# A change to a kernel

A Trainium2 kernel in Tile for eight cores. Each change is traced through the code before it is run; then its result is given, and at the end why.

## The inputs

From the reference program:

~~~python
kernel_name = 'mk_audio_tower_d1_tok_audfeat1024_r4_675259'
~~~

The reference program's inputs, by name, type and shape, before any split over the cores:

~~~text
x: bfloat16 [8, 750, 256]
L0_tok_W: bfloat16 [256, 768]
L0_tok_b: bfloat16 [256]
L0_attn_Wk: bfloat16 [256, 256]
L0_attn_Wq: bfloat16 [256, 256]
L0_attn_Wv: bfloat16 [256, 256]
L0_attn_Wp: bfloat16 [256, 256]
L0_attn_bp: bfloat16 [256]
L0_ffn_w1: bfloat16 [4, 256, 1024]
L0_ffn_b1: bfloat16 [4, 1024]
L0_ffn_w2: bfloat16 [4, 1024, 256]
L0_ffn_b2: bfloat16 [4, 256]
L0_ffn_wr: bfloat16 [256, 4]
L0_ffn_br: bfloat16 [4]
~~~

## The kernel

This version passes the check below.

~~~python
import numpy as np
import ml_dtypes
import concourse.bass as bass
import concourse.tile as tile
from concourse import mybir
from concourse.libnrt import PhysicalAddress, get_dma_mask_from_physical, logical_to_physical_core_id
BF = mybir.dt.bfloat16
F32 = mybir.dt.float32
ACT = mybir.ActivationFunctionType
ALU = mybir.AluOpType
AX = mybir.AxisListType
ENG = mybir.EngineType
T = 744
TS = [128, 128, 128, 128, 128, 104]
Q0 = [0, 384]
QN = [384, 360]
EXP_SET = "natural_log_exp_and_others"
GELU_SET = "gelu_and_others"
def input_shard_spec():
    return {"x": (("core_a", "core_b", "hbm"), None, None)}
def _consts():
    ident = np.eye(128, dtype=np.float32)
    mix = np.zeros((3, 128, 128), np.float32)
    onesp = np.zeros((3, 128, 128), np.float32)
    for k in range(3):
        for a in range(4):
            for b in range(4):
                if a != b:
                    mix[k, 32 * a, 32 * b + k] = 1.0
        for b in range(4):
            onesp[k, 0:4, 32 * b + k] = 1.0
    row0 = np.zeros((128, 128), np.float32)
    row0[0, :] = 1.0
    return np.concatenate([ident, row0, *mix, *onesp], axis=1).astype(ml_dtypes.bfloat16)
def _cf():
    p = np.arange(128)
    even = ((p % 32) < 16).astype(np.float32)
    tri = np.zeros((4, 4), np.float32)
    for e in range(4):
        for j in range(e):
            tri[e, j] = 1.0
    eps = np.full((128, 1), 1e-5, np.float32)
    hm = (p[:, None] // 16 == np.arange(8)[None, :]).astype(np.float32)
    return np.concatenate(
        [even[:, None], 1 - even[:, None], np.tile(tri.reshape(1, 16), (128, 1)), eps, hm], axis=1
    ).astype(np.float32)
def kernel(tc, ins, outs):
    nc = tc.nc
    out = outs[0]
    x = ins["x"]
    V, S, G, PE = nc.vector, nc.scalar, nc.gpsimd, nc.tensor
    cdram = nc.inline_tensor(_consts(), name="kconst_bf")
    cfdram = nc.inline_tensor(_cf(), name="kconst_f")
    with (
        tc.sbuf_pool(name="per", bufs=1) as per,
        tc.sbuf_pool(name="work", bufs=2) as work,
        tc.sbuf_pool(name="slow", bufs=1) as slow,
        tc.psum_pool(name="psS", bufs=2) as psS,
        tc.psum_pool(name="psO", bufs=1) as psO,
        tc.psum_pool(name="psM", bufs=1) as psM,
        tc.psum_pool(name="psF", bufs=2) as psF,
    ):
        cb = per.tile([128, 8, 128], BF, name="cb")
        cf = per.tile([128, 27], F32, name="cf")
        xs = per.tile([128, 6, 256], BF, name="xs")
        tw = per.tile([128, 2, 768], BF, name="tw")
        aw = per.tile([128, 4, 2, 256], BF, name="aw")
        w1 = [per.tile([128, 2, 1024], BF, name=f"w1_{e}") for e in range(4)]
        w2 = [per.tile([128, 8, 256], BF, name=f"w2_{e}") for e in range(4)]
        b1r = per.tile([32, 128], BF, name="b1r")
        b2r = per.tile([4, 256], BF, name="b2r")
        wr = per.tile([128, 2, 4], BF, name="wr")
        bb = per.tile([128, 2, 256], BF, name="bb")
        bbc = per.tile([128, 256], BF, name="bbc")
        bpb = per.tile([128, 256], BF, name="bpb")
        brb = per.tile([128, 4], BF, name="brb")
        xT = [per.tile([128, 2, 512], BF, name="xTa"), per.tile([128, 2, 384], BF, name="xTb")]
        twT = per.tile([128, 6, 256], BF, name="twT")
        awT = [per.tile([128, 2, 256], BF, name=f"awT{i}") for i in range(4)]
        h = [per.tile([128, 256], F32, name=f"h{i}") for i in range(6)]
        h2 = [per.tile([128, 256], F32, name=f"hr{i}") for i in range(6)]
        lgs = [per.tile([128, 3, 4], F32, name=f"lgs{i}") for i in range(2)]
        sels = [per.tile([128, 3, 4], F32, name=f"sels{i}") for i in range(2)]
        anchor = [per.tile([128, 1], F32, name=f"anc{i}") for i in range(2)]
        hn = [per.tile([128, 3, 256], BF, name=f"hn{i}") for i in range(2)]
        hnT = [per.tile([128, 2, 384], BF, name=f"hnT{i}") for i in range(2)]
        qT = [per.tile([128, 2, 384], BF, name=f"qT{i}") for i in range(2)]
        kM = [per.tile([128, 2, 8, 384], BF, name=f"kM{i}") for i in range(2)]
        v1 = [per.tile([128, 3, 16, 17], BF, name=f"v1_{i}") for i in range(2)]
        b1c = per.tile([128, 32], F32, name="b1c")
        gpad = per.tile([128, 32], BF, name="gpad")
        cg = per.tile([128, 256], BF, name="cg")
        dmat = per.tile([128, 3, 256], BF, name="dmat")
        y = [per.tile([128, 3, 256], BF, name=f"y{i}") for i in range(2)]
        yT = [per.tile([128, 2, 384], BF, name=f"yT{i}") for i in range(2)]
        xnT = [per.tile([128, 2, 384], BF, name=f"xnT{i}") for i in range(2)]
        gt = [per.tile([128, 3, 4], F32, name=f"gt{i}") for i in range(2)]
        gp = [per.tile([128, 4, 32], BF, name=f"gp{i}") for i in range(2)]
        ot = [per.tile([128, 3, 256], BF, name=f"ot{i}") for i in range(2)]
        hT = [[per.tile([128, 8, 384], BF, name=f"hT{e}")] for e in range(4)]
        rcs = [per.tile([128, 2, 3, 8, 1], F32, name=f"rc{i}") for i in range(2)]
        flag = [per.tile([1, 1], mybir.dt.int32, name=f"flag{i}") for i in range(2)]
        Pt = [per.tile([128, 2, 384], BF, name=f"P{i}") for i in range(8)]
        pcount = [0]
        every = per.tile([128, 7, 6, 256], BF, name="every")
        warm = per.tile([128, 512], BF, name="warm")
        V.memset(warm[:], 0.0)
        nc.sync.dma_start(xs[:, 0:2, :], x[0, 0:256, :].rearrange("(t p) d -> p t d", p=128))
        nc.scalar.dma_start(cb[:, 0:2, :], cdram[:, 0:256].rearrange("p (k c) -> p k c", c=128))
        nc.sync.dma_start(xs[:, 2:4, :], x[0, 256:512, :].rearrange("(t p) d -> p t d", p=128))
        nc.scalar.dma_start(tw[:], ins["L0_tok_W"][:, :].rearrange("(c p) d -> p c d", p=128))
        nc.scalar.dma_start(b1r[:], ins["L0_ffn_b1"][:, :].rearrange("e (m p) -> (e m) p", p=128))
        for i, n in ((0, "Wq"), (1, "Wk"), (2, "Wv"), (3, "Wp")):
            nc.sync.dma_start(aw[:, i, :, :], ins["L0_attn_" + n][:, :].rearrange("(c p) d -> p c d", p=128))
        V.memset(bb[:], 0.0)
        G.dma_start(cf[:], cfdram[:, :])
        nc.sync.dma_start(bb[0:1, 0, :], ins["L0_tok_b"][:].unsqueeze(0))
        nc.sync.dma_start(xs[:, 4, :], x[0, 512:640, :])
        nc.sync.dma_start(xs[0:110, 5, :], x[0, 640:750, :])
        nc.sync.dma_start(bb[0:1, 1, :], ins["L0_attn_bp"][:].unsqueeze(0))
        nc.sync.dma_start(bbc[:], ins["L0_tok_b"][:].unsqueeze(0).broadcast_to([128, 256]))
        nc.sync.dma_start(wr[:], ins["L0_ffn_wr"][:, :].rearrange("(c p) e -> p c e", p=128))
        nc.sync.dma_start(brb[:], ins["L0_ffn_br"][:].unsqueeze(0).broadcast_to([128, 4]))
        for e in range(4):
            nc.sync.dma_start(w1[e][:], ins["L0_ffn_w1"][e, :, :].rearrange("(c p) h -> p c h", p=128))
        nc.sync.dma_start(bpb[:], ins["L0_attn_bp"][:].unsqueeze(0).broadcast_to([128, 256]))
        nc.sync.dma_start(b2r[:], ins["L0_ffn_b2"][:, :])
        nc.sync.dma_start(cb[:, 2:8, :], cdram[:, 256:1024].rearrange("p (k c) -> p k c", c=128))
        for e in range(4):
            nc.sync.dma_start(w2[e][:], ins["L0_ffn_w2"][e, :, :].rearrange("(m p) d -> p m d", p=128))
        ident = cb[:, 0, :]
        row0 = cb[:, 1, :]
        onesc = per.tile([128, 1], BF, name="onesc")
        V.memset(onesc[:], 1.0)
        V.memset(v1[0][:, :, :, 16:17], 1.0)
        V.memset(v1[1][:, :, :, 16:17], 1.0)
        for P in Pt:
            G.memset(P[:, :, 232:384], 0.0)
        G.memset(gp[0][:], 0.0)
        G.memset(gp[1][:], 0.0)
        G.memset(ot[1][:, 2, :], 0.0)
        V.memset(rcs[0][:], 1.0)
        V.memset(rcs[1][:], 1.0)
        nhalf = per.tile([128, 3], F32, name="nhalf")
        V.memset(nhalf[:], -0.5)
        man = tc.manual_schedule(engines={ENG.Activation})
        man.__enter__()
        S.preload_act_table_set(GELU_SET)
        def big(dt=F32, n=512):
            return psS.tile([128, 2, n], dt, name="S", tag="S")
        def misc(shape, dt=F32):
            return psM.tile(shape, dt, name="m", tag="m")
        def fbank(shape, dt=F32):
            return psF.tile(shape, dt, name="f", tag="f")
        def obank(shape, dt=F32):
            return psO.tile(shape, dt, name="po", tag="po")
        def xpose_x(g):
            tl = range(0, 4) if g == 0 else range(4, 6)
            if g == 0:
                for c in range(2):
                    p = fbank([128, 512], BF)
                    for k, i in enumerate(tl):
                        PE.transpose(p[:, k * 128:k * 128 + 128], xs[:, i, c * 128:(c + 1) * 128], ident)
                    (V.tensor_copy if c == 0 else S.copy)(xT[0][:, c, :], p[:])
                V.tensor_copy(xT[1][:, :, 0:128], xT[0][:, :, 384:512])
                return
            p = misc([128, 2, 256], BF)
            for c in range(2):
                for k, i in enumerate(tl):
                    n = 128 if i < 5 else 110
                    PE.transpose(p[:, c, k * 128:k * 128 + n], xs[0:n, i, c * 128:(c + 1) * 128], ident[0:n, 0:n])
            V.tensor_copy(xT[1][:, :, 128:366], p[:, :, 0:238])
        def xpose_tw():
            for o in range(2):
                p = misc([128, 768], BF) if o == 0 else obank([128, 768], BF)
                for k in range(6):
                    PE.transpose(p[:, k * 128:(k + 1) * 128], tw[:, o, k * 128:(k + 1) * 128], ident)
                pv = p[:].rearrange("p (k o) -> p k o", k=6)
                if o == 0:
                    V.tensor_copy(twT[:, :, 0:128], pv)
                else:
                    S.copy(twT[:, 0:3, 128:256], pv[:, 0:3, :])
                    S.copy(twT[:, 3:6, 128:256], pv[:, 3:6, :])
        def xpose_aw(w, dve):
            p = big(BF, 1024)
            for m in range(2):
                for o in range(2):
                    for c in range(2):
                        PE.transpose(p[:, m, (c * 2 + o) * 128:(c * 2 + o + 1) * 128], aw[:, w + m, o, c * 128:(c + 1) * 128], ident)
            for m in range(2):
                (V.tensor_copy if dve else S.copy)(awT[w + m][:].rearrange("p c q -> p (c q)"), p[:, m, 0:512])
        lnw = {}
        def conv_tile(hf, k):
            if k == 0:
                lnw[hf] = (work.tile([128, 3, 6], F32, name="st"), work.tile([128, 3, 2], F32, name="mv"))
                if hf == 1:
                    V.memset(lnw[hf][1][:], 1.0)
            st, mv = lnw[hf]
            n = TS[3 * hf + k]
            hk = h[3 * hf + k]
            if (hf, k) in ((0, 2), (1, 0)):
                p = big()[:, 0, 0:256]
            else:
                p = fbank([128, 256])
            pk = p[0:n, :]
            if hf == 0:
                PE.matmul(pk, row0[:, 0:n], bb[:, 0, :], start=True, stop=False)
            for j in range(3):
                for c in range(2):
                    t0 = k * 128 + 3 * j
                    PE.matmul(pk, xT[hf][:, c, t0:t0 + n], twT[:, j * 2 + c, :], start=(hf == 1 and j == 0 and c == 0), stop=(j == 2 and c == 1))
            if hf == 0:
                V.bn_stats(st[0:n, k, :], pk)
                V.bn_aggr(mv[0:n, k, :], st[0:n, k, :])
                if k == 2:
                    ln1_rs(0)
                S.copy(hk[0:n, :], pk)
            else:
                V.tensor_tensor(hk[0:n, :], pk, bbc[0:n, :], op=ALU.add)
                V.bn_stats(st[0:n, k, :], hk[0:n, :])
                V.bn_aggr(mv[0:n, k, :], st[0:n, k, :])
        def ln1_rs(hf):
            mv = lnw[hf][1]
            rs = work.tile([128, 3], F32, name="rs")
            S.activation(rs[:], mv[:, :, 1], ACT.Ln, bias=cf[:, 18:19])
            S.activation(rs[:], rs[:], ACT.Exp, scale=-0.5)
            lnw[hf] = lnw[hf] + (rs,)
        def ln1(hf):
            if hf == 1:
                ln1_rs(hf)
            st, mv, rs = lnw[hf]
            for k in range(3):
                n = TS[3 * hf + k]
                V.tensor_scalar(hn[hf][0:n, k, :], h[3 * hf + k][0:n, :], mv[0:n, k, 0:1], rs[0:n, k:k + 1], op0=ALU.subtract, op1=ALU.mult)
        def xpose(dst, src, hf, psum):
            for c in range(2):
                for k in range(3):
                    n = TS[3 * hf + k]
                    PE.transpose(psum[:, c, k * 128:k * 128 + n], src[0:n, k, c * 128:(c + 1) * 128], ident[0:n, 0:n])
            V.tensor_copy(dst[:, :, 0:QN[hf]], psum[:, :, 0:QN[hf]])
        def qk(hf, hg):
            n = QN[hf]
            for w in (1, 0):
                p = fbank([128, 384])
                for c in range(2):
                    PE.matmul(p[:, 0:n], awT[w][:, c, hg * 128:(hg + 1) * 128], hnT[hf][:, c, 0:n], start=(c == 0), stop=(c == 1))
                if w == 0:
                    if hf == 0 and hg == 0:
                        S.copy(qT[hf][:, hg, 0:n], p[:, 0:n])
                    else:
                        V.tensor_copy(qT[hf][:, hg, 0:n], p[:, 0:n])
                else:
                    kk = work.tile([128, 384], BF, name="kk")
                    V.tensor_copy(kk[:, 0:n], p[:, 0:n])
                    for hl in range(8):
                        V.tensor_scalar(kM[hf][:, hg, hl, 0:n], kk[:, 0:n], cf[:, 19 + hl:20 + hl], None, op0=ALU.mult)
        def vproj(hf):
            for k in range(3):
                n = TS[3 * hf + k]
                p = fbank([128, 256])
                for c in range(2):
                    PE.matmul(p[0:n, :], hnT[hf][:, c, k * 128:k * 128 + n], awT[2][:, c, :], start=(c == 0), stop=(c == 1))
                V.tensor_copy(v1[hf][0:n, k, :, 0:16], p[0:n, :].rearrange("p (h d) -> p h d", h=16))
        UNITS = [
            [[(0, 0, 384)], [(1, 128, 256), (2, 256, 128)]],
            [[(0, 0, 360)], [(1, 0, 360)], [(2, 0, 360)], [(3, 0, 360)], [(4, 128, 232), (5, 256, 104)]],
        ]
        po_t = {}
        po_new = set()
        def unit_qk(hf, hg, pr, u):
            st = big()
            for a in range(2):
                off = 0
                for (kt, qo, n) in UNITS[hf][u]:
                    kn = TS[kt]
                    PE.matmul(
                        st[0:kn, a, off:off + n],
                        kM[kt // 3][:, hg, 2 * pr + a, (kt % 3) * 128:(kt % 3) * 128 + kn],
                        qT[hf][:, hg, qo:qo + n],
                        start=True, stop=True, skip_group_check=True,
                    )
                    off += n
            return st
        def unit_exp(hf, u, st, P):
            off = 0
            for (kt, qo, n) in UNITS[hf][u]:
                kn = TS[kt]
                S.activation(P[0:kn, :, off:off + n], st[0:kn, :, off:off + n], ACT.Exp, scale=0.25)
                if kt >= 3 * hf:
                    G.affine_select(
                        P[0:kn, :, off:off + kn], P[0:kn, :, off:off + kn],
                        pattern=[[0, 2], [1, kn]], compare_op=ALU.is_ge, fill=0.0, base=0, channel_multiplier=-1,
                    )
                off += n
        def av(hf, hg, pr, u, P):
            if (hf, hg) not in po_t:
                po_t[hf, hg] = psO.tile([128, 3, 136], F32, name="po", tag="po")
                po_new.add((hf, hg))
            po = po_t[hf, hg]
            for a in range(2):
                hl = 2 * pr + a
                off = 0
                for (kt, qo, nn) in UNITS[hf][u]:
                    kn = TS[kt]
                    for qt in range(qo // 128, 3):
                        g = hf * 3 + qt
                        c0 = off + qt * 128 - qo
                        PE.matmul(
                            po[:, qt, hl * 17:hl * 17 + 17],
                            P[0:kn, a, c0:c0 + 128],
                            v1[kt // 3][0:kn, kt % 3, hg * 8 + hl, :],
                            start=(hf, hg) in po_new, stop=(kt == g), skip_group_check=True,
                        )
                        po_new.discard((hf, hg))
                    off += nn
        def norm(hf, hg):
            po = po_t[hf, hg]
            pv = po[:].rearrange("p t (h d) -> p t h d", d=17)
            rc = rcs[hf][:, hg]
            for (a, b, n) in ([(0, 3, 128)] if hf == 0 else [(0, 2, 128), (2, 3, 104)]):
                V.reciprocal(rc[0:n, a:b], pv[0:n, a:b, :, 16:17])
                V.tensor_tensor(
                    y[hf][0:n, a:b, hg * 128:(hg + 1) * 128].rearrange("p t (h d) -> p t h d", d=16),
                    pv[0:n, a:b, :, 0:16], rc[0:n, a:b].broadcast_to([n, b - a, 8, 16]), op=ALU.mult)
        def check(hf):
            r = rcs[hf][:].rearrange("p a b c d -> p (a b c d)")
            mm = work.tile([128, 2], F32, name="mm")
            ok = work.tile([128, 2], F32, name="ok")
            bad = work.tile([128, 1], BF, name="bad")
            V.tensor_reduce(mm[:, 0:1], r, axis=AX.X, op=ALU.max)
            V.tensor_reduce(mm[:, 1:2], r, axis=AX.X, op=ALU.min)
            V.tensor_scalar(ok[:, 0:1], mm[:, 0:1], 1e20, None, op0=ALU.is_le)
            V.tensor_scalar(ok[:, 1:2], mm[:, 1:2], 1e-30, ok[:, 0:1], op0=ALU.is_ge, op1=ALU.mult)
            V.tensor_scalar(bad[:], ok[:, 1:2], -1.0, 1.0, op0=ALU.mult, op1=ALU.add)
            pf = misc([1, 1])
            PE.matmul(pf[:], bad[:], onesc[:], start=True, stop=True)
            V.tensor_copy(flag[hf][:], pf[:])
        def safe_attention(hf):
            wk = [min(384, T - 384 * b) for b in range(hf + 1)]
            with tc.For_i(0, 8, 1) as hl:
                for hg in range(2):
                    for qt in range(3):
                        g = 3 * hf + qt
                        n = TS[g]
                        st = big()
                        for b in range(hf + 1):
                            w = min(wk[b], 128 * (g + 1) - 384 * b)
                            PE.matmul(st[0:n, b, 0:w], qT[hf][:, hg, qt * 128:qt * 128 + n],
                                      kM[b][:, hg, bass.ds(hl, 1), 0:w].rearrange("p h t -> p (h t)"), start=True, stop=True)
                        nk = min(T, 128 * (g + 1))
                        sc = slow.tile([128, 768], F32, name="sc")
                        for b in range(hf + 1):
                            w = min(wk[b], nk - 384 * b)
                            V.tensor_copy(sc[0:n, 384 * b:384 * b + w], st[0:n, b, 0:w])
                        G.affine_select(sc[0:n, 128 * g:128 * g + n], sc[0:n, 128 * g:128 * g + n], pattern=[[-1, n]],
                                        compare_op=ALU.is_ge, fill=-3e38, base=0, channel_multiplier=1)
                        mx = work.tile([128, 1], F32, name="mx")
                        V.tensor_reduce(mx[0:n], sc[0:n, 0:nk], axis=AX.X, op=ALU.max)
                        V.tensor_scalar(sc[0:n, 0:nk], sc[0:n, 0:nk], mx[0:n], None, op0=ALU.subtract)
                        pq = slow.tile([128, 768], BF, name="pq")
                        S.activation(pq[0:n, 0:nk], sc[0:n, 0:nk], ACT.Exp, scale=0.25)
                        pt = psS.tile([128, 8, 128], BF, name="S", tag="S")
                        for kt in range(g + 1):
                            kn = TS[kt]
                            PE.transpose(pt[0:kn, kt, 0:n], pq[0:n, 128 * kt:128 * kt + kn], ident[0:n, 0:n])
                        ptb = slow.tile([128, 6, 128], BF, name="ptb")
                        if g == 5:
                            V.tensor_copy(ptb[:, 0:5, 0:n], pt[:, 0:5, 0:n])
                            V.tensor_copy(ptb[0:104, 5, 0:n], pt[0:104, 5, 0:n])
                        else:
                            V.tensor_copy(ptb[:, 0:g + 1, 0:n], pt[:, 0:g + 1, 0:n])
                        po = misc([128, 17])
                        for kt in range(g + 1):
                            kn = TS[kt]
                            PE.matmul(po[0:n, :], ptb[0:kn, kt, 0:n], v1[kt // 3][0:kn, kt % 3, bass.ds(hl + 8 * hg, 1), :].rearrange("p h d -> p (h d)"), start=(kt == 0), stop=(kt == g))
                        rq = work.tile([128, 1], F32, name="rq")
                        V.reciprocal(rq[0:n], po[0:n, 16:17])
                        V.tensor_scalar(y[hf][0:n, qt, bass.ds(hl * 16 + 128 * hg, 16)], po[0:n, 0:16], rq[0:n], None, op0=ALU.mult)
        def guard(hf):
            nonlocal man
            man.__exit__(None, None, None)
            rv = nc.values_load(flag[hf][:], min_val=0, max_val=128)
            with tc.If(rv != 0, preferred_fallthrough_block=False):
                S.preload_act_table_set(EXP_SET)
                safe_attention(hf)
                S.preload_act_table_set(GELU_SET)
                for c in range(2):
                    y_xpose(hf, c)
                mv, rs = proj(hf)
                xn = ln2(hf, mv, rs)
                xn_xpose(hf, xn)
            man = tc.manual_schedule(engines={ENG.Activation})
            man.__enter__()
            S.copy(anchor[hf][:], xnT[hf][:, 0, 0:1])
        def y_xpose(hf, c):
            pt = misc([128, 384], BF)
            for k in range(3):
                n = TS[3 * hf + k]
                PE.transpose(pt[:, k * 128:k * 128 + n], y[hf][0:n, k, c * 128:(c + 1) * 128], ident[0:n, 0:n])
            V.tensor_copy(yT[hf][:, c, 0:QN[hf]], pt[:, 0:QN[hf]])
        def proj(hf):
            st = work.tile([128, 3, 6], F32, name="st")
            mv = work.tile([128, 3, 2], F32, name="mv")
            rs = work.tile([128, 3], F32, name="rs")
            if hf == 1:
                V.memset(mv[:], 1.0)
            for k in range(3):
                i = 3 * hf + k
                n = TS[i]
                p = ((obank, misc, fbank)[k] if hf == 1 else fbank)([128, 256])[0:n, :]
                if hf == 0:
                    PE.matmul(p, row0[:, 0:n], bb[:, 1, :], start=True, stop=False, skip_group_check=True)
                for c in range(2):
                    PE.matmul(p, yT[hf][:, c, k * 128:k * 128 + n], awT[3][:, c, :], start=(hf == 1 and c == 0), stop=(c == 1), skip_group_check=True)
                V.tensor_tensor(h2[i][0:n, :], p, h[i][0:n, :], op=ALU.add)
                V.bn_stats(st[0:n, k, :], h2[i][0:n, :])
                V.bn_aggr(mv[0:n, k, :], st[0:n, k, :])
            return mv, rs
        def ln2(hf, mv, rs):
            G.tensor_scalar(rs[:], mv[:, :, 1], 1e-5, None, op0=ALU.add)
            G.tensor_tensor(rs[:], rs[:], nhalf[:], op=ALU.pow)
            xn = work.tile([128, 3, 256], BF, name="xn")
            for k in range(3):
                i = 3 * hf + k
                n = TS[i]
                V.tensor_scalar(xn[0:n, k, :], h2[i][0:n, :], mv[0:n, k, 0:1], rs[0:n, k:k + 1], op0=ALU.subtract, op1=ALU.mult)
            return xn
        def xn_xpose(hf, xn):
            pt = misc([128, 2, 384], BF)
            xpose(xnT[hf], xn, hf, pt)
        def router(hf):
            lg, sel = lgs[hf], sels[hf]
            if hf == 1:
                V.memset(lg[:], 0.0)
            pl = misc([128, 3, 4])
            for k in range(3):
                n = TS[3 * hf + k]
                for c in range(2):
                    PE.matmul(pl[0:n, k, :], xnT[hf][:, c, k * 128:k * 128 + n], wr[:, c, :], start=(c == 0), stop=(c == 1))
            for (a, b, n) in ([(0, 3, 128)] if hf == 0 else [(0, 2, 128), (2, 3, 104)]):
                V.tensor_tensor(lg[0:n, a:b, :], pl[0:n, a:b, :], brb[0:n].unsqueeze(1).broadcast_to([n, b - a, 4]), op=ALU.add)
            cmp = work.tile([128, 3, 4, 4], F32, name="cmp")
            eq = work.tile([128, 3, 4, 4], F32, name="eq")
            sm = work.tile([128, 3, 1], F32, name="sm")
            sl_ = work.tile([128, 3, 4], F32, name="sl_")
            lj = lg[:].unsqueeze(2).broadcast_to([128, 3, 4, 4])
            le = lg[:].unsqueeze(3).broadcast_to([128, 3, 4, 4])
            tri = cf[:, 2:18].rearrange("p (a b) -> p a b", a=4).unsqueeze(1).broadcast_to([128, 3, 4, 4])
            V.tensor_tensor(cmp[:], lj, le, op=ALU.is_gt)
            V.tensor_tensor(eq[:], lj, le, op=ALU.is_equal)
            V.tensor_tensor(eq[:], eq[:], tri, op=ALU.mult)
            V.tensor_tensor(cmp[:], cmp[:], eq[:], op=ALU.add)
            V.tensor_reduce(sel[:], cmp[:], axis=AX.X, op=ALU.add)
            V.tensor_scalar(sel[:], sel[:], 1.5, None, op0=ALU.is_lt)
            V.tensor_tensor(sl_[:], sel[:], lg[:], op=ALU.mult)
            V.tensor_reduce(sm[:], sl_[:], axis=AX.X, op=ALU.add)
            V.scalar_tensor_tensor(lg[:], lg[:], 2.0, sm[:].broadcast_to([128, 3, 4]), op0=ALU.mult, op1=ALU.subtract)
        def gates(hf):
            sel = sels[hf]
            th = work.tile([128, 3, 4], F32, name="th")
            S.activation(th[:], lgs[hf][:], ACT.Tanh, scale=0.5)
            V.tensor_scalar(th[:], th[:], 0.5, 0.5, op0=ALU.mult, op1=ALU.add)
            V.tensor_tensor(gt[hf][:], th[:], sel[:], op=ALU.mult)
            V.tensor_copy(gp[hf][:, :, 0:3], gt[hf][:].rearrange("p t e -> p e t"))
        def base(hf):
            p = misc([128, 128], BF)
            PE.transpose(p[:], gp[hf][:].rearrange("p a b -> p (a b)"), ident)
            gT = work.tile([128, 128], BF, name="gT")
            V.tensor_copy(gT[:], p[:])
            for k in range(3):
                n = TS[3 * hf + k]
                p2 = misc([128, 256])
                PE.matmul(p2[:], gT[:], dmat[:, k, :], start=True, stop=True)
                V.tensor_tensor(h2[3 * hf + k][0:n, :], p2[0:n, :], h2[3 * hf + k][0:n, :], op=ALU.add)
        def expert_consts(a, b):
            if a == 0:
                st["pc"] = misc([128, 256])
                PE.matmul(st["pc"][:], warm[:, 0:128], warm[:, 0:256], start=True, stop=False, skip_group_check=True)
            pc = st["pc"]
            for m in range(a, b):
                for e in range(4):
                    PE.matmul(pc[32 * e:32 * e + 1, :], gpad[:, e * 8 + m:e * 8 + m + 1], w2[e][:, m, :], start=False, stop=(m == 7), tile_position=(0, 32 * e), skip_group_check=True)
            if b == 8:
                V.tensor_copy(cg[:], pc[:])
        def dmats():
            for k in range(3):
                pd = misc([128, 256])
                PE.matmul(pd[:], cb[:, 2 + k, :], cg[:], start=True, stop=False)
                PE.matmul(pd[:], cb[0:4, 5 + k, :], b2r[:], start=False, stop=True)
                V.tensor_copy(dmat[:, k, :], pd[:])
        def b1prep():
            pb = misc([128, 32], BF)
            PE.transpose(pb[:], b1r[:], ident[0:32, 0:32])
            V.tensor_copy(b1c[:], pb[:])
        def ffn1(hf, e, mp):
            qn = QN[hf]
            p = big()
            for a in range(2):
                m = 2 * mp + a
                for c in range(2):
                    PE.matmul(p[:, a, 0:qn], w1[e][:, c, m * 128:(m + 1) * 128], xnT[hf][:, c, 0:qn], start=(c == 0), stop=(c == 1))
            for a in range(2):
                m = 2 * mp + a
                S.activation(hT[e][0][:, m, 0:qn], p[:, a, 0:qn], ACT.Gelu, bias=b1c[:, e * 8 + m:e * 8 + m + 1])
        def ffn2_mm(hf, e, k, bank):
            n = TS[3 * hf + k]
            p = bank([128, 256])
            for m in range(8):
                PE.matmul(p[0:n, :], hT[e][0][:, m, k * 128:k * 128 + n], w2[e][:, m, :], start=(m == 0), stop=(m == 7))
            return p
        def ffn2_add(hf, e, k, p):
            i = 3 * hf + k
            n = TS[i]
            o = h2[i][0:n, :] if e < 3 else ot[hf][0:n, k, :]
            V.scalar_tensor_tensor(o, p[0:n, :], gt[hf][0:n, k, e:e + 1], h2[i][0:n, :], op0=ALU.mult, op1=ALU.add)
        def ffn2(hf, e, k):
            ffn2_add(hf, e, k, ffn2_mm(hf, e, k, fbank))
        pw = fbank([128, 512])
        for _ in range(7):
            PE.matmul(pw[:], warm[:, 0:128], warm[:], start=True, stop=True)
        xpose_x(0)
        xpose_tw()
        xpose_aw(0, True)
        b1prep()
        S.activation(gpad[:], b1c[:], ACT.Gelu)
        S.preload_act_table_set(EXP_SET)
        conv_tile(0, 0)
        xpose_x(1)
        conv_tile(0, 1)
        conv_tile(0, 2)
        ln1(0)
        xpose_aw(2, False)
        conv_tile(1, 0)
        for c in range(2):
            p = misc([128, 384], BF) if c == 0 else obank([128, 384], BF)
            for k in range(3):
                PE.transpose(p[:, k * 128:k * 128 + 128], hn[0][:, k, c * 128:(c + 1) * 128], ident)
            (V.tensor_copy if c == 0 else S.copy)(hnT[0][:, c, :], p[:])
        qk(0, 0)
        fillers = []
        def fill(n=1):
            for _ in range(n):
                if fillers:
                    fillers.pop(0)()
        pend = []
        def flush(keep=0):
            while len(pend) > keep:
                for f in pend.pop(0):
                    f()
        def block(hf, hg, d):
            return [(hf, hg, d, u) for u in range(len(UNITS[hf]))]
        def attn(seq):
            def scores(v):
                hf, hg, d, u = v
                return [unit_qk(hf, hg, pr, u) for pr in (2 * d, 2 * d + 1)]
            sts = scores(seq[0])
            for i, (hf, hg, d, u) in enumerate(seq):
                prs = (2 * d, 2 * d + 1)
                Ps = [Pt[(pcount[0] + k) % 8] for k in range(2)]
                pcount[0] += 2
                for st, P in zip(sts, Ps):
                    unit_exp(hf, u, st, P)
                if i + 1 < len(seq):
                    sts = scores(seq[i + 1])
                flush(1)
                fill(1)
                todo = []
                pend.append(todo)
                for pr, P in zip(prs, Ps):
                    todo.append(lambda hf=hf, hg=hg, pr=pr, P=P, u=u: av(hf, hg, pr, u, P))
                if d == 1 and u == len(UNITS[hf]) - 1:
                    todo.append(lambda hf=hf, hg=hg: norm(hf, hg))
                    todo.append(lambda hf=hf, hg=hg: y_xpose(hf, hg))
                    if (hf, hg) == (0, 1):
                        todo.append(lambda hf=hf: check(hf))
        fillers += [lambda: (vproj(0), conv_tile(1, 1)), lambda: (qk(0, 1), conv_tile(1, 2)), lambda: None, lambda: None, lambda: (ln1(1), xpose(hnT[1], hn[1], 1, misc([128, 2, 384], BF))),
                    lambda: qk(1, 0), lambda: vproj(1)]
        st = {}
        def f_proj(hf):
            st["mv"] = proj(hf)
        def f_ln2(hf):
            st["xn"] = ln2(hf, *st["mv"])
            if hf == 1:
                xn_xpose(hf, st["xn"])
        fillers += [lambda: None, lambda: qk(1, 1), lambda: f_proj(0), lambda: expert_consts(0, 4), lambda: (f_ln2(0), expert_consts(4, 8)), lambda: None, lambda: None, lambda: None, lambda: xn_xpose(0, st['xn'])]
        d1 = block(1, 0, 1)
        attn(block(0, 0, 0) + block(0, 0, 1) + block(0, 1, 0) + block(0, 1, 1) + block(1, 0, 0) + d1[:3])
        S.preload_act_table_set(GELU_SET)
        guard(0)
        for k in range(3):
            n = TS[3 + k]
            V.tensor_tensor(h[3 + k][0:n, :], h[3 + k][0:n, :], bpb[0:n, :], op=ALU.add)
        for mp in range(4):
            ffn1(0, 0, mp)
        router(0)
        gates(0)
        for e in range(1, 3):
            for mp in range(4):
                ffn1(0, e, mp)
            if e == 1:
                dmats()
                base(0)
        S.preload_act_table_set(EXP_SET)
        fillers += [lambda: None] * 2
        fillers += [lambda e=e, k=k: ffn2(0, e, k) for e in range(3) for k in range(3)]
        attn(d1[3:] + block(1, 1, 0) + block(1, 1, 1))
        flush()
        f_proj(1)
        check(1)
        f_ln2(1)
        S.preload_act_table_set(GELU_SET)
        for mp in range(4):
            ffn1(0, 3, mp)
        fill(99)
        pl = [ffn2_mm(0, 3, k, (fbank, fbank, obank)[k]) for k in range(3)]
        guard(1)
        for k in range(3):
            ffn2_add(0, 3, k, pl[k])
        for mp in range(4):
            ffn1(1, 0, mp)
        router(1)
        gates(1)
        base(1)
        for e in range(1, 4):
            for mp in range(4):
                ffn1(1, e, mp)
                if e < 3 and mp < 3:
                    ffn2(1, e - 1, mp)
                if e == 3 and mp in (1, 3):
                    ffn2(1, 2, mp // 2)
        ffn2(1, 3, 0)
        ffn2(1, 3, 1)
        ffn2(1, 2, 2)
        ffn2(1, 3, 2)
        man.__exit__(None, None, None)
        parts = [(0, 0, 3), (1, 0, 1), (1, 1, 2), (1, 2, 3)]
        def root_of(arm):
            base = arm.logical - arm.logical % 8
            return logical_to_physical_core_id(base, arm.node_id_4, trn_type="TRN2")
        with tc.collective(replica_groups=[list(range(8))], shared_outs=[every[:]], sems=len(parts)) as cc:
            for arm in tc.SwitchCoreId([ENG.Pool, ENG.SP, ENG.Activation], n=512):
                rank = arm.logical % 8
                dst = root_of(arm)
                if rank != 0:
                    pa = PhysicalAddress.from_phys(dst, node_id=arm.node_id_4)
                    mask = get_dma_mask_from_physical(arm.pa.phys, dst)
                    for i, (hf, a, b) in enumerate(parts):
                        cc.remote_dma(
                            every[:, rank - 1, 3 * hf + a:3 * hf + b, :].rearrange("p t d -> p (t d)"),
                            ot[hf][:, a:b, :].rearrange("p t d -> p (t d)"),
                            remote_sem=cc.sems[i], pid=pa.pnc, routing_id=pa.rid, dma_engine_mask=mask)
                else:
                    cc.wait_entry_barrier(synchronizes=[every[:]])
                    total = sum(
                        get_dma_mask_from_physical(
                            logical_to_physical_core_id(arm.logical + r, arm.node_id_4, trn_type="TRN2"), dst).bit_count()
                        for r in range(1, 8))
                    for i, (hf, a, b) in enumerate(parts):
                        for t in range(a, b):
                            g = 3 * hf + t
                            n = TS[g]
                            nc.scalar.dma_start(out[0, g * 128:g * 128 + n, :], ot[hf][0:n, t, :])
                        cc.wait_inc(cc.sems[i], total, acquire=[every[:, :, 3 * hf + a:3 * hf + b, :]])
                        for t in range(a, b):
                            g = 3 * hf + t
                            n = TS[g]
                            nc.sync.dma_start(out[1:8, g * 128:g * 128 + n, :].rearrange("r p d -> p r d"), every[0:n, :, g, :])
~~~

## The check

Each version is built for the chip and then run in the instruction-level simulator with its race detector on. The run must end, and the outputs must be finite and agree with the reference within bounds. A version can fail by a data race, a semaphore race, a deadlock, NaN or inf, wrong values, a read of memory that it has not written, or a refusal by the build. The simulator fills memory that was never written with NaN and refuses most reads of bytes that still belong to an earlier tile. Tile gives a tile its slot at its first write; tiles of one tag take their slots in the order in which the code first writes them, while other ready work may be reordered; a deadlock over slots is found when the kernel is built.

## Change 1, to the kernel above

~~~diff
--- before.py
+++ after.py
@@ -386,19 +386,22 @@
                 S.preload_act_table_set(GELU_SET)
                 for c in range(2):
                     y_xpose(hf, c)
-                mv, rs = proj(hf)
+                mv, rs = proj(hf, (misc,) * 3)
                 xn = ln2(hf, mv, rs)
                 xn_xpose(hf, xn)
             man = tc.manual_schedule(engines={ENG.Activation})
             man.__enter__()
-            S.copy(anchor[hf][:], xnT[hf][:, 0, 0:1])
+            if hf == 0:
+                S.copy(anchor[hf][:], xnT[hf][:, 0, 0:1])
+            else:
+                S.copy(ot[0][:, 1:3, 0], xnT[hf][:, 0, 0:2])
         def y_xpose(hf, c):
             pt = misc([128, 384], BF)
             for k in range(3):
                 n = TS[3 * hf + k]
                 PE.transpose(pt[:, k * 128:k * 128 + n], y[hf][0:n, k, c * 128:(c + 1) * 128], ident[0:n, 0:n])
             V.tensor_copy(yT[hf][:, c, 0:QN[hf]], pt[:, 0:QN[hf]])
-        def proj(hf):
+        def proj(hf, banks=None):
             st = work.tile([128, 3, 6], F32, name="st")
             mv = work.tile([128, 3, 2], F32, name="mv")
             rs = work.tile([128, 3], F32, name="rs")
@@ -407,7 +410,7 @@
             for k in range(3):
                 i = 3 * hf + k
                 n = TS[i]
-                p = ((obank, misc, fbank)[k] if hf == 1 else fbank)([128, 256])[0:n, :]
+                p = (banks or ((fbank,) * 3, (obank, misc, fbank))[hf])[k]([128, 256])[0:n, :]
                 if hf == 0:
                     PE.matmul(p, row0[:, 0:n], bb[:, 1, :], start=True, stop=False, skip_group_check=True)
                 for c in range(2):
~~~

### Trace

1. Hunks, in order.
   - In `guard`, `proj(hf)` becomes `proj(hf, (misc,) * 3)`, so its three PSUM tiles come from psM, tag "m", bufs=1.
   - The anchor copy is kept for hf 0. For hf 1 it becomes `S.copy(ot[0][:, 1:3, 0], xnT[hf][:, 0, 0:2])`, and `anchor[1]` loses its only use.
   - `proj` gains `banks=None`, and the tile line picks from `banks` or from a pair indexed by `hf`.

2. The selector, by hand. `banks or ((fbank,) * 3, (obank, misc, fbank))[hf]`: subscription binds before `or`, so with None hf 0 gives three fbank and hf 1 gives obank, misc, fbank. `f_proj(0)` and `f_proj(1)` therefore take the same banks as before. With the tuple, `[k]` picks misc each time. No alteration outside the guards.

3. Does [128, 256] F32 fit the misc slot? It is 1024 bytes per partition. The tag already holds `misc([128, 2, 384], BF)`, 1536 bytes, and `expert_consts` and `base` already take [128, 256] F32 there. One 2 KiB bank holds it.

4. Can three misc tiles in a row lock on one slot? For k=0 the matmuls write p, then `V.tensor_tensor(h2[i][0:n, :], p, h[i][0:n, :], op=ALU.add)` is its last reader. `bn_stats` reads h2, not p. The slot frees before k=1 writes, and likewise for k=2. The preceding user, `y_xpose(hf, 1)`, ends with its copy to yT; the next, `xn_xpose`, writes after the k=2 add. The chain runs straight.

5. Is a misc tile held open across either guard? At guard(0) the sequence has 8 + 5 + 3 = 16 trips and there are 7 + 9 = 16 fillers, so `expert_consts(4, 8)` has run and its copy to `cg` has closed that tile. The pended `av` work holds only psO. At guard(1), `check(1)` closes pf with the copy to flag, and `xn_xpose` closes its tile. psM is free both times.

6. Accumulation flags in the reused bank. For hf 0 the row0 matmul has `start=True`; for hf 1 the c=0 matmul has it. By the Trainium skill's PSUM page, such a matmul clears the bank's written-bits over the quadrants it writes and overwrites, so leftovers from the previous misc tile are not added. Rows 104 to 127 at k=2, hf 1, are neither written nor read.

7. The new copy, operands. Destination `ot[0][:, 1:3, 0]` is [128, 2] bf16 in SBUF, step 256 elements, partitions from dim 0. Source `xnT[1][:, 0, 0:2]` is [128, 2] bf16. Two-byte elements start on two-byte addresses. ScalarE may read and write SBUF. The source was filled by `xpose`, columns 0 to 359, before guard(1), and possibly again inside the If.

8. Does scratch data survive in the output? `ffn2_add(0, 3, k, pl[k])` comes later in the code and writes `ot[0][0:n, k, :]` with n=128, all 256 columns, for k=1 and 2. The copy touches column 0 of those two only. Tile records the write-after-write and orders VectorE behind ScalarE; `remote_dma` and the out stores follow the adds. The values are replaced.

9. Does that new edge close a cycle? Adds k=1 and 2 can no longer move ahead of the If, since the copy reads xnT[1], which the If writes. So pl[1] in psF and pl[2] in psO stay held through guard(1). With the old bank choice, `proj` inside would ask for obank while pl[2] waits on the copy: a cycle. After the change, what does the If take? `safe_attention` takes `big()`, the "S" tag and misc; `y_xpose`, `proj` and `xn_xpose` take misc. None takes psF or psO, so hunk one is exactly what breaks that cycle.

10. After guard(1). The copy is first in ScalarE's order, ahead of the Gelus of `ffn1(1, 0, mp)`, and waits only on the If. The adds then release psF and psO; the next fbank user is `ffn2(1, 0, 0)`, written later. `router` and `base` use misc. hT[3] was read by the pl matmuls before `ffn1(1, 3, mp)` rewrites it.

11. `anchor[1]` now has no write and no read, so no unwritten bytes are consumed; whether the builder objects to an unused tile is not shown by the printed lines. At hf 0 the anchor is unchanged.

12. Weighing: no certain fault was found. The riskiest new access is the ScalarE write into `ot[0]`, closed by `o = h2[i][0:n, :] if e < 3 else ot[hf][0:n, k, :]`, which overwrites it; the slot hazard it creates is closed by `proj(hf, (misc,) * 3)`. The forecast is a pass.

Verdict before the run: it passes the check (chance of passing: 88 in 100).

### Result

The version passed the check.

## Why change 1 passed

A near version deadlocked:

~~~text
concourse.bass_interp.DeadlockException: Deadlock detected!
Tile po_2077 (needed by I-1860, BassTileConditionalBlock from kernel.py::383) is waiting for a slot of tag 'po' (without tag= or offset=, a tile's tag is its name) of pool 'psO' (bufs=1); all of that tag's slots are held by po_1836.
If the tiles on a line above must be live at the same time, raise bufs= for their tag or give some of them another tag.
Core 0, ins I-2111, InstTensorCopy from kernel.py::397 deadlocked waiting for instruction I-2108, InstTensorCopy from kernel.py::240 to complete in instruction I-2111
[cut]
~~~

From that version to this one:

~~~diff
--- before.py
+++ after.py
@@ -387,5 +387,5 @@
                 for c in range(2):
                     y_xpose(hf, c)
-                mv, rs = proj(hf)
+                mv, rs = proj(hf, (misc,) * 3)
                 xn = ln2(hf, mv, rs)
                 xn_xpose(hf, xn)
@@ -402,5 +402,5 @@
                 PE.transpose(pt[:, k * 128:k * 128 + n], y[hf][0:n, k, c * 128:(c + 1) * 128], ident[0:n, 0:n])
             V.tensor_copy(yT[hf][:, c, 0:QN[hf]], pt[:, 0:QN[hf]])
-        def proj(hf):
+        def proj(hf, banks=None):
             st = work.tile([128, 3, 6], F32, name="st")
             mv = work.tile([128, 3, 2], F32, name="mv")
@@ -411,5 +411,5 @@
                 i = 3 * hf + k
                 n = TS[i]
-                p = ((obank, misc, fbank)[k] if hf == 1 else fbank)([128, 256])[0:n, :]
+                p = (banks or ((fbank,) * 3, (obank, misc, fbank))[hf])[k]([128, 256])[0:n, :]
                 if hf == 0:
                     PE.matmul(p, row0[:, 0:n], bb[:, 1, :], start=True, stop=False, skip_group_check=True)
~~~

The risk is the scratch copy at guard(1). `S.copy(ot[0][:, 1:3, 0], xnT[hf][:, 0, 0:2])` reads what the If may rewrite, and the adds k=1 and k=2 rewrite `ot[0]` after it. So `pl[2]`, taken by `obank`, keeps psO's only slot until the If has ended.

In the near version `proj(hf)` inside guard(1) took `(obank, misc, fbank)`, so the If itself needed psO. The message says this: `po_2077`, needed by the conditional block, waits for tag 'po' with bufs=1, held by `po_1836`, likely `pl[2]`. I-2111 is likely the scratch copy, waiting for I-2108, likely the copy to `xnT` in `xpose`. The If waits for the slot, the slot for the add, the add for the copy, and the copy for the If.

`mv, rs = proj(hf, (misc,) * 3)` cuts the ring. Each misc tile is last read by the add into `h2`, so the next can follow, and nothing inside the If names psO or psF. In the kernel before the change the copy wrote `anchor`, so no add to `ot[0]` had to wait for the If. The rule, a slot held across a block that needs it, comes from the message and the code.

On a chip. No chip run of this version is shown, and a pass in the simulator leaves that open.

The trace in hindsight. The forecast was right. Step 9 decided it: it found the ring through psO and the line that breaks it, and the near version's message names the same pool and tag. Steps 4 and 5, that misc runs straight and is free at both guards, are borne out by the build and the run. Recounted: 8 + 5 + 3 = 16 trips and 7 + 9 = 16 fillers; 1024 bytes against 1536 in the misc slot; the next `fbank` user is `ffn2(1, 0, 0)`. The result settles step 11's doubt: the builder accepts the unused `anchor[1]`.

To carry over. When a new write makes the readers of a held PSUM tile wait for a conditional block, list every pool tag the block takes and check that those tiles hold no slot that the block needs.
